# A change to a kernel

A Trainium2 kernel in raw Bass. Each change is traced through the code before it is run; then its result is given, and at the end why.

## The inputs

The reference program's inputs, by name, type and shape:

~~~text
x: float32 [4, 512, 512]
ctx_1024: float32 [4, 512, 256]
L0_xattn_Wq: float32 [128, 256]
L0_xattn_bq: float32 [128]
L0_xattn_Wk: float32 [128, 256]
L0_xattn_bk: float32 [128]
L0_ffn_w1: float32 [2048, 512]
L0_ffn_b1: float32 [2048]
L0_ffn_w2: float32 [512, 2048]
L0_ffn_b2: float32 [512]
~~~

## The kernel

This version passes the check below. Parts that the changes do not touch are left out, as marked.

~~~python
from contextlib import ExitStack
import concourse.bass as bass
from concourse import mybir
from concourse.alu_op_type import AluOpType as ALU
ACT = mybir.ActivationFunctionType
AX = mybir.AxisListType
F32 = mybir.dt.float32
F16 = mybir.dt.float16
U8 = mybir.dt.uint8
I32 = mybir.dt.int32
LN_SCALE = 2.0 ** 10
PROB_SCALE = 2.0 ** 15
HIDDEN_TOP = 2.0 ** 14
LN_EPS = 1e-5
QUANT_EPS = 1e-8
WARM_UP = 10
WARM_UP_2 = 4
ROUND = 1.5 * 2.0 ** 23
def xattn_ffn(nc, x, ctx_in, Wq, bq, Wk, bk, w1, b1, w2, b2, out):
    B, L, D = x.shape
    C = ctx_in.shape[2]
    H = Wq.shape[0]
    F = w1.shape[0]
    P = 128
    NT = L // P
    NC = C // P
    ND = D // P
    NF = F // P
    Q = 4
    R = P // Q
    NCH = 8
    WN = F * D // P
    CH = WN // NCH
    GROUPS = NF // 4
    EARLY = 2
    LAST = B - 1
    B1, W1, W2 = 0, 1, 2
    assert ctx_in.shape[1] == L and D == L and H == P and D == ND * P and B == 4
    with ExitStack() as stack:
        def sb(name, shape, dt=F32):
            return stack.enter_context(nc.sbuf_tensor(name, shape, dt))
        def sem(name):
            return stack.enter_context(nc.semaphore(name))
        x_sb = sb("x_sb", [P, B, NT, D])
        w1_raw = sb("w1_raw", [P, NF, D])
        w2_raw = sb("w2_raw", [P, ND, F])
        w1T = sb("w1T", [P, NF, ND, P], F16)
        x2T = sb("x2T", [P, 2, 2, 2, ND, L // 2], F16)
        gT_hi = sb("gT_hi", [P, NF, L], F16)
        gT_lo = sb("gT_lo", [P, NF, L], F16)
        xn = sb("xn", [P, NT, D])
# ... lines 52 to 58 left out
        WT = sb("WT", [P, 2, NC, H])
        abs_out = sb("abs_out", [P, CH], U8)
        b2_sb = sb("b2_sb", [P, D])
        ident = sb("ident", [P, P])
# ... lines 63 to 91 left out
        ST = 2 * NT * D
        w1_stage = w1_flat[:, WN // 2:WN].bitcast(F16).rearrange("p (n v m) -> p n v m", v=2, m=NT * D)
        w2_stage = w2_flat.bitcast(F16).rearrange("p (n v m) -> p n v m", v=2, m=NT * D)
        lo_stage = gT_lo[:].rearrange("p k t -> p (k t)").rearrange("p (n v m) -> p n v m", v=2, m=NT * D)
        w2_ternary = w1_stage[:, 0].rearrange("p v m -> p (v m)").rearrange("p (n c) -> p n c", c=CH)
        N_TERNARY = 4
        def x2_stage(b):
            return lo_stage[:, 0] if b == 0 else w1_stage[:, b % 2]
        def xn_stage(b):
            return w2_stage[:, 0]
        def probs_stage(b):
            return w2_stage[:, 1]
        def stage_tile(stage, v, t):
            return stage[:, v].rearrange("p (j t m) -> p t j m", j=ND, t=NT)[:, t]
        def x2_stage_tile(b, v, t):
            return x2_stage(b)[:, v].rearrange("p (h j t m) -> p h t j m", h=2, j=ND, t=NT // 2)[:, t // 2, t % 2]
        def by_blocks(tile):
            return tile.rearrange("p (j m) -> p j m", j=ND)
        turned = [w1T[:].rearrange("p k j f -> p (k j f)"), gT_hi[:].rearrange("p k t -> p (k t)"),
                  w2_flat.bitcast(F16)[:, 2 * ST:4 * ST]]
        def turned_half(b, n):
            return turned[min(b, EARLY)][:, n * ST:(n + 1) * ST].rearrange("p (v j t) -> p v j t", v=2, j=ND)
        def xnT(b):
            return turned_half(b, 0)
        def probsT(b):
            return turned_half(b, 1)
        ps_t = [stack.enter_context(nc.psum_tensor(f"ps_t{i}", [P, L], F32)) for i in range(4)]
        ps_e = [stack.enter_context(nc.psum_tensor(f"ps_e{i}", [P, L], F32)) for i in range(4)]
        W_here, b1_here, bqk_here, ctx_here = sem("W_here"), sem("b1_here"), sem("bqk_here"), sem("ctx_here")
        x_here = [sem(f"x_here{b}") for b in range(B)]
        w_here = [[sem(f"w{m + 1}_here{h}") for h in range(2)] for m in range(2)]
        b2_here, out_done = sem("b2_here"), sem("out_done")
        w1T_here = [sem(f"w1T_here{c}") for c in range(NCH)]
        w2T_here = [sem(f"w2T_here{c}") for c in range(NCH)]
        x2T_here = [sem(f"x2T_here{b}") for b in range(B)]
        xnT_here = [sem(f"xnT_here{b}") for b in range(EARLY, B)]
        probsT_here = [sem(f"probsT_here{b}") for b in range(EARLY, B)]
        ident_zero, ident_done = sem("ident_zero"), sem("ident_done")
        rstd_done, xn_done = sem("rstd_done"), sem("xn_done")
        rstd2_done, x2n_done = sem("rstd2_done"), sem("x2n_done")
# ... lines 132 to 137 left out
        WT_done, qkT_done, exp_done, abs_done = sem("WT_done"), sem("qkT_done"), sem("exp_done"), sem("abs_done")
        probsT_hi_done, xnT_hi_done = sem("probsT_hi_done"), sem("xnT_hi_done")
        x2_hi_done, xn_hi_done, probs_hi_done = sem("x2_hi_done"), sem("xn_hi_done"), sem("probs_hi_done")
# ... lines 141 to 147 left out
        max_done, inv_done, x2_done, y_done = sem("max_done"), sem("inv_done"), sem("x2_done"), sem("y_done")
        abs_row_done, total_read, inv_scale_done = sem("abs_row_done"), sem("total_read"), sem("inv_scale_done")
        tern_done = sem("tern_done")
        bound_step, h_scale_done = sem("bound_step"), sem("h_scale_done")
        x2_lo_done, xn_lo_done, probs_lo_done = sem("x2_lo_done"), sem("xn_lo_done"), sem("probs_lo_done")
        bank_read = [sem(f"bank_read{j}") for j in range(4)]
        N_PROBS0, N_XN1, N_PROBS1 = 0, 1, 2
        def n_hidden(b, g):
            return 3 + GROUPS * b + g
        def xn_bank(b, j):
            return ps_e[j] if b == 0 else ps_t[j]
        def qk_bank(b, s):
            return ps_t[s] if b in (1, EARLY) else ps_e[s]
        def scores_bank(b, t):
            return ps_e[t] if b <= EARLY else ps_e[t % 2]
        def chunk_source(m, c):
            if m == 0:
                return w1_flat[:, c * CH:(c + 1) * CH]
            return w2_raw[:, :, 2 * P * c:2 * P * (c + 1)]
        def chunk_whole(m, c):
            src = chunk_source(m, c)
            if m == 0:
                return src.bitcast(F16)[:, 0:CH]
            return src.bitcast(F16)[:, :, 0:2 * P]
        HALVES = (slice(0, D // 2), slice(D // 2, D))
        LAST_BANKS = (ps_e[3], ps_e[0])
        def y_bank(b, t):
            return ps_e[t] if b == 0 else ps_e[2 + t % 2]
        def attn_bank(b, t):
            return ps_e[t] if b < EARLY else ps_e[t % 2]
# ... lines 178 to 180 left out
        w_views = [w1.rearrange("(k p) d -> p k d", p=P), w2.rearrange("(j p) f -> p j f", p=P)]
        b1_view = b1.rearrange("(k c) -> k c", k=NF)
        raws = [w1_raw, w2_raw]
        block = stack.enter_context(nc.Block())
        @block.sync
        def _(sp):
            def load_ctx(b):
                if b:
                    sp.wait_ge(ctxT_ready, b)
                for q in range(Q):
                    sp.dma_start(ctx_sb[q * R:(q + 1) * R], ctx_view[b, q]).then_inc(ctx_here, 16)
            def load_x(b):
                sp.dma_start(x_sb[:, b], x_tiles[b]).then_inc(x_here[b], 16)
            def load_w(m, h):
                n = raws[m].shape[1] // 4
                for i in (2 * h, 2 * h + 1):
                    sp.dma_start(raws[m][:, i * n:(i + 1) * n, :], w_views[m][:, i * n:(i + 1) * n, :]).then_inc(w_here[m][h], 16)
            def turn(dst, stage, v, here):
                sp.dma_start_transpose(dst[:, v].rearrange("p j (t k) -> p (j t) k", t=NT), stage[:, v]).then_inc(here, 16)
            def turn_x2(b):
                if b >= 2:
                    sp.wait_ge(hidden_ready, NF * (b - 1))
                for v, done in enumerate((x2_hi_done, x2_lo_done)):
                    sp.wait_ge(done, NT * (b + 1))
                    sp.dma_start_transpose(x2T[:, b % 2, v].rearrange("p h j (t k) -> p (h j t) k", k=P),
                                           x2_stage(b)[:, v]).then_inc(x2T_here[b], 16)
            def turn_first_x2(h):
                for v, done in enumerate((x2_hi_done, x2_lo_done)):
                    sp.wait_ge(done, NT // 2 * (h + 1))
                    sp.dma_start_transpose(x2T[:, 0, v, h].rearrange("p j (t k) -> p (j t) k", k=P),
                                           x2_stage(0)[:, v, h * NT * D // 2:(h + 1) * NT * D // 2]).then_inc(x2T_here[0], 16)
            def turn_xn(b):
                if b > EARLY:
                    sp.wait_ge(attn_ready, NT * b)
                sp.wait_ge(xn_hi_done, NT * (b - EARLY + 1))
                turn(xnT(b), xn_stage(b), 0, xnT_here[b - EARLY])
                sp.wait_ge(xn_lo_done, NT * (b - EARLY + 1))
                turn(xnT(b), xn_stage(b), 1, xnT_here[b - EARLY])
            def turn_probs(b):
                sp.wait_ge(probs_hi_done, NT * (b - EARLY + 1))
                turn(probsT(b), probs_stage(b), 0, probsT_here[b - EARLY])
                sp.wait_ge(probs_lo_done, NT * (b - EARLY + 1))
                turn(probsT(b), probs_stage(b), 1, probsT_here[b - EARLY])
            def turn_w1(c):
                sp.wait_ge(tern_done, c + 1)
                sp.dma_start_transpose(w1T[:, 2 * c:2 * c + 2].rearrange("p k j f -> p (k j) f"),
                                       chunk_whole(0, c)).then_inc(w1T_here[c], 16)
            def turn_w2(c):
                if c == 0:
                    for n in range(NCH // 2):
                        sp.wait_ge(w1T_here[n], 16)
                sp.wait_ge(tern_done, NCH + c + 1)
                sp.dma_start_transpose(w2T[:, 2 * c:2 * c + 2].rearrange("p k (j e) -> p (k j) e", j=ND),
                                       w2_ternary[:, c % N_TERNARY]).then_inc(w2T_here[c], 16)
            def store(b, tiles=range(NT)):
                for t in tiles:
                    sp.wait_ge(y_done, NT * b + t + 1)
                    sp.dma_start(out_tiles[b, :, t], x_sb[:, b, t]).then_inc(out_done, 16)
            load_ctx(0)
            load_x(0)
            sp.dma_start(bqk[:, 0:1], bq.rearrange("(p a) -> p a", a=1)).then_inc(bqk_here, 16)
            sp.dma_start(bqk[:, 1:2], bk.rearrange("(p a) -> p a", a=1)).then_inc(bqk_here, 16)
            load_ctx(1)
            load_x(1)
            load_w(0, 0)
            load_w(0, 1)
            load_w(1, 0)
            load_w(1, 1)
            load_ctx(2)
            sp.dma_start(b2_sb[:], b2.rearrange("(a d) -> a d", a=1).to_broadcast([P, D])).then_inc(b2_here, 16)
            load_x(2)
            load_x(3)
            turn_first_x2(0)
            turn_w1(0)
            turn_first_x2(1)
            for c in range(1, NCH):
                turn_w1(c)
            load_ctx(3)
            for c in range(NCH):
                turn_w2(c)
            turn_x2(1)
            turn_xn(2)
# ... lines 263 to 276 left out
        def _(pool):
            def inverse_std(c, ve, r, step, n, done):
                pool.wait_ge(step, 2 * n + 2)
                nc.gpsimd.tensor_tensor(r[:, c], ve[:, c], minus_half[:, c], ALU.pow).then_inc(done, 1)
                pool.wait_ge(done, n + 1)
            def layernorm(b):
                inverse_std(slice(0, NT), var_eps, rstd, ln_step, b, rstd_done)
                if 0 < b <= EARLY:
                    pool.wait_ge(xnT_ready, ND * b)
                elif b > EARLY:
                    pool.wait_ge(xn_hi_done, NT * (b - EARLY))
                    pool.wait_ge(xn_lo_done, NT * (b - EARLY))
                for t in range(NT):
                    nc.gpsimd.tensor_scalar(xn[:, t], x_sb[:, b, t], neg_mean[:, t:t + 1], rstd[:, t:t + 1],
                                            ALU.add, ALU.mult).then_inc(xn_done, 1)
            def layernorm2(b, tiles=range(NT), step=None):
                inverse_std(slice(tiles[0], tiles[-1] + 1), var_eps2, rstd2, ln2_step, b + 1 if step is None else step,
                            rstd2_done)
                if b:
                    pool.wait_ge(x2_hi_done, NT * b)
                    pool.wait_ge(x2_lo_done, NT * b)
                else:
                    pool.wait_ge(WT_ready, 1)
                for t in tiles:
                    nc.gpsimd.tensor_scalar(x2n[:, t], x_sb[:, b, t], neg_mean2[:, t:t + 1], rstd2[:, t:t + 1],
                                            ALU.add, ALU.mult).then_inc(x2n_done, 1)
            def normalise_probs(b):
                for t in range(NT):
                    pool.wait_ge(inv_done, NT * b + t + 1)
                    nc.gpsimd.tensor_scalar(probs[:, t], probs[:, t], row_inv[:, t:t + 1], PROB_SCALE,
                                            ALU.mult, ALU.mult).then_inc(probs_done, 1)
            def add_b2(b):
                if b == 0:
                    pool.wait_ge(b2_here, 16)
                for t in range(NT):
                    pool.wait_ge(x2n_done, NT * b + t + 1)
                    nc.gpsimd.tensor_tensor(x_sb[:, b, t], x_sb[:, b, t], b2_sb[:], ALU.add).then_inc(b2_added, 1)
            def round_weights(m):
                pool.wait_ge(inv_scale_done, m + 1)
                for c in range(NCH):
                    src = chunk_source(m, c)
                    nc.gpsimd.tensor_scalar(src, src, inv_scale[:, m:m + 1], ROUND, ALU.mult,
                                            ALU.add).then_inc(scaled, 1)
                    pool.wait_ge(scaled, NCH * m + c + 1)
                    nc.gpsimd.tensor_scalar(chunk_whole(m, c), src, -ROUND, 1.0, ALU.add,
                                            ALU.mult).then_inc(rounded, 1)
            nc.gpsimd.memset(ident[:], 0.0).then_inc(ident_zero, 1)
            pool.wait_ge(ident_zero, 1)
            nc.gpsimd.affine_select(out=ident[:], in_=ident[:], compare_op=ALU.not_equal, fill=1.0, base=0,
                                    pattern=[[-1, P]], channel_multiplier=1).then_inc(ident_done, 1)
            pool.wait_ge(minus_half_done, 1)
            layernorm(0)
            normalise_probs(0)
            layernorm(1)
            normalise_probs(1)
            layernorm2(0, range(0, 2), 0)
            layernorm2(0, range(2, NT), 1)
            round_weights(0)
            round_weights(1)
# ... lines 336 to 347 left out
        def _(pe):
            def warm_up(times):
                for _ in range(times):
                    nc.tensor.matmul(ps_e[0][:], gT_lo[:, 0, 0:P], gT_lo[:, 0], start=True, stop=True)
            def project(b, free):
                pe.wait_ge(ctxT_ready, b + 1)
                for s in range(2):
                    free(s)
                    for k in range(NC):
                        mm = nc.tensor.matmul(qk_bank(b, s)[:], WT[:, s, k], ctxT[:, k], start=(k == 0),
                                              stop=(k == NC - 1))
                    mm.then_inc(qk_ready, 1)
            def scores(b, tiles, free):
                pe.wait_ge(qkT_done, 2 * b + 2)
                for t in tiles:
                    free(t)
                    nc.tensor.matmul(scores_bank(b, t)[:], qkT[:, 0, t * P:(t + 1) * P], qkT[:, 1], start=True,
                                     stop=True).then_inc(scores_ready, 1)
            def turn_xn(b):
                pe.wait_ge(xn_done, NT * b + NT)
                for j in range(ND):
                    if b:
                        pe.wait_ge(bank_read[j], N_XN1)
                    else:
                        pe.wait_ge(exp_done, j + 1)
                    for t in range(NT):
                        mm = nc.tensor.transpose(xn_bank(b, j)[:, t * P:(t + 1) * P], xn[:, t, j * P:(j + 1) * P], ident[:])
                    mm.then_inc(xnT_ready, 1)
            def turn_probs(b):
                pe.wait_ge(probs_done, NT * b + NT)
                for j in range(NT):
                    if b:
                        pe.wait_ge(bank_read[j], N_PROBS1)
                    elif j < 2:
                        pe.wait_ge(qkT_done, 2 + j + 1)
                    elif j == 3:
                        pe.wait_ge(total_read, B1 + 1)
                    for t in range(NT):
                        mm = nc.tensor.transpose(ps_t[j][:, t * P:(t + 1) * P], probs[:, t, j * P:(j + 1) * P], ident[:])
                    mm.then_inc(probsT_ready, 1)
            def total(m, bank):
                pe.wait_ge(ones_done, 1)
                pe.wait_ge(abs_row_done, m + 1)
                nc.tensor.matmul(bank[:, 0:1], ones[:], abs_row[:, m:m + 1], start=True, stop=True).then_inc(total_ready, 1)
            def attend(b, free, tiles):
                for t in tiles:
                    free(t)
                    for n, (u, v) in enumerate(((0, 0), (1, 0), (0, 1))):
                        for j in range(NT):
                            if t == 0 and b < EARLY:
                                if n == 0 and j == 0:
                                    pe.wait_ge(xnT_hi_done, ND * b + ND)
                                if n == 0:
                                    pe.wait_ge(probsT_hi_done, NT * b + j + 1)
                                if n == 1 and b == 0:
                                    pe.wait_ge(xn0_read, j + 1)
                                if n == 1 and b == 1:
                                    pe.wait_ge(bank_read[j], N_XN1 + 1)
                                if n == 2:
                                    pe.wait_ge(bank_read[j], (N_PROBS1 if b else N_PROBS0) + 1)
                            if t == 0 and b >= EARLY and n == 0 and j == 0:
                                pe.wait_ge(xnT_here[b - EARLY], 32)
                                pe.wait_ge(probsT_here[b - EARLY], 32)
                            mm = nc.tensor.matmul(attn_bank(b, t)[:], xnT(b)[:, u, j, t * P:(t + 1) * P],
                                                  probsT(b)[:, v, j], start=(n == 0 and j == 0),
                                                  stop=(n == 2 and j == NT - 1))
                    mm.then_inc(attn_ready, 1)
            def hidden(b, g):
                if g == 0:
                    pe.wait_ge(x2T_here[b], 32 if b else 64)
                for t in range(4):
                    if b == 0 and t % 2 == 0:
                        pe.wait_ge(w1T_here[2 * g + t // 2], 16)
                    if b == 0 and g == 0 and t == 3:
                        pe.wait_ge(total_read, W2 + 1)
                    pe.wait_ge(bank_read[t], n_hidden(b, g))
                    k = g * 4 + t
                    for v in range(2):
                        for j in range(ND):
                            mm = nc.tensor.matmul(ps_t[t][:], w1T[:, k, j], x2T[:, b % 2, v, :, j],
                                                  start=(v == 0 and j == 0), stop=(v == 1 and j == ND - 1))
                    mm.then_inc(hidden_ready, 1)
            def first_output():
                for k in range(NF):
                    if k % 2 == 0:
                        pe.wait_ge(w2T_here[k // 2], 16)
                    pe.wait_ge(bank_read[k % 4], n_hidden(0, k // 4) + 1)
                    for t in range(NT):
                        if k == 0:
                            pe.wait_ge(exp_done, NT * EARLY + t + 1)
                        for part in (gT_hi, gT_lo):
                            mm = nc.tensor.matmul(y_bank(0, t)[:], part[:, k, t * P:(t + 1) * P], w2T[:, k],
                                                  start=(k == 0 and part is gT_hi), stop=(k == NF - 1 and part is gT_lo))
                        if k == NF - 1:
                            mm.then_inc(y_ready, 1)
            def output(b, t):
                pe.wait_ge(y_done, NT * b + t - 1)
# ... lines 445 to 473 left out
            def free(t):
                if t == 3:
                    pe.wait_ge(b1_col_done, 1)
            scores(0, range(NT), free)
            project(1, lambda k: None)
            turn_xn(0)
            turn_probs(0)
            scores(1, range(NT), lambda t: pe.wait_ge(xn0_read, t + 1))
            turn_xn(1)
            attend(0, lambda t: pe.wait_ge(exp_done, NT + t + 1), [0, 1])
            turn_probs(1)
            attend(0, lambda t: pe.wait_ge(exp_done, NT + t + 1), [2, 3])
            pe.wait_ge(bank_read[3], N_PROBS1 + 1)
            total(W1, ps_t[3])
            attend(1, lambda t: pe.wait_ge(x2_done, t + 1), range(3))
            project(2, lambda s: pe.wait_ge(bank_read[s], N_PROBS1 + 1))
            attend(1, lambda t: pe.wait_ge(x2_done, t + 1), [3])
            pe.wait_ge(total_read, W1 + 1)
            total(W2, ps_t[3])
            scores(2, range(NT), lambda t: pe.wait_ge(x2_done, NT + t + 1))
            def scores_free(b):
                def free(t):
                    if t >= 2:
                        pe.wait_ge(exp_done, NT * b + t - 1)
                return free
            def attend_free(b):
                def free(t):
                    if b == EARLY and t < 2:
                        pe.wait_ge(y_done, t + 1)
                    elif t < 2:
                        pe.wait_ge(exp_done, NT * b + t + 3)
                    else:
                        pe.wait_ge(x2_done, NT * b + t - 1)
                return free
            for g in range(GROUPS):
                hidden(0, g)
            first_output()
            for b in (1, 2):
# ... lines 512 to 541 left out
        def _(act):
            def copy_qk(b):
                for s in range(2):
                    act.wait_ge(qk_ready, 2 * b + s + 1)
                    nc.scalar.activation(qkT[:, s], qk_bank(b, s)[:], ACT.Identity,
                                         bias=bqk[:, s:s + 1]).then_inc(qkT_done, 1)
            def exps(b, tiles=range(NT)):
                for t in tiles:
                    act.wait_ge(max_done, NT * b + t + 1)
                    nc.scalar.activation(probs[:, t], scores_bank(b, t)[:], ACT.Exp, bias=row_max[:, t:t + 1],
                                         accum_out=row_sum[:, t:t + 1]).then_inc(exp_done, 1)
            def high_turned_probs(b):
                for j in range(NT):
                    act.wait_ge(probsT_ready, NT * b + j + 1)
                    nc.scalar.copy(probsT(b)[:, 0, j], ps_t[j][:]).then_inc(probsT_hi_done, 1)
            def high_turned_xn(b):
                for j in range(ND):
                    act.wait_ge(xnT_ready, ND * b + j + 1)
                    nc.scalar.copy(xnT(b)[:, 0, j], xn_bank(b, j)[:]).then_inc(xnT_hi_done, 1)
            def high_x2(b, tiles=range(NT)):
                if b == 1:
                    act.wait_ge(w1T_here[6], 16)
                    act.wait_ge(w1T_here[7], 16)
                elif b == 2:
                    for n in range(N_TERNARY):
                        act.wait_ge(w2T_here[NCH - 1 - n], 16)
                elif b == 3:
                    act.wait_ge(x2T_here[1], 32)
                for t in tiles:
                    act.wait_ge(x2n_done, NT * b + t + 1)
                    nc.scalar.copy(x2_stage_tile(b, 0, t), by_blocks(x2n[:, t])).then_inc(x2_hi_done, 1)
            def high_xn(b):
                if b == EARLY:
                    act.wait_ge(tern_done, 2 * NCH)
                else:
                    act.wait_ge(xnT_here[0], 32)
                    act.wait_ge(probsT_here[0], 32)
                for t in range(NT):
                    act.wait_ge(xn_done, NT * b + t + 1)
                    nc.scalar.copy(stage_tile(xn_stage(b), 0, t), by_blocks(xn[:, t])).then_inc(xn_hi_done, 1)
            def high_probs(b):
                for t in range(NT):
                    act.wait_ge(probs_done, NT * b + t + 1)
                    nc.scalar.copy(stage_tile(probs_stage(b), 0, t), by_blocks(probs[:, t])).then_inc(probs_hi_done, 1)
            def sum_abs(m, chunks):
                flat = raws[m][:].rearrange("p a b -> p (a b)")
                for c in chunks:
                    if c % (NCH // 2) == 0:
                        act.wait_ge(w_here[m][c // (NCH // 2)], 16 * 2)
                    if m or c:
                        act.wait_ge(abs_done, NCH * m + c)
                    nc.scalar.activation(abs_out[:], flat[:, c * CH:(c + 1) * CH], ACT.Abs,
                                         accum_out=abs_sum[:, m, c:c + 1]).then_inc(abs_done, 1)
            def gelus(b, g):
                for pair in range(2):
                    for t in (2 * pair, 2 * pair + 1):
                        k = 4 * g + t
                        act.wait_ge(hidden_ready, NF * b + k + 1)
                        nc.scalar.activation(ps_t[t][:], ps_t[t][:], ACT.Gelu, scale=1.0 / LN_SCALE,
                                             bias=b1_col[:, k:k + 1]).then_inc(gelu_done, 1)
                    for t in (2 * pair, 2 * pair + 1):
                        k = 4 * g + t
                        act.wait_ge(gelu_done, NF * b + k + 1)
                        nc.scalar.activation(gT_hi[:, k], ps_t[t][:], ACT.Identity,
                                             scale=h_scale[:, 0:1]).then_inc(gT_hi_done, 1)
# ... lines 607 to 616 left out
            high_turned_probs(0)
            sum_abs(0, (0, 1))
            exps(1)
            high_turned_xn(1)
            sum_abs(0, (2, 3, 4, 5))
            high_turned_probs(1)
            sum_abs(0, (6, 7))
            high_x2(0, (0, 1))
            sum_abs(1, (0, 1, 2))
            high_x2(0, (2, 3))
            sum_abs(1, range(3, 7))
            copy_qk(2)
            sum_abs(1, (7,))
            exps(2)
            act.wait_ge(h_scale_done, 1)
            for g in range(GROUPS):
                gelus(0, g)
# ... lines 634 to 650 left out
        def _(dve):
            def turn_ctx(b):
                dve.wait_ge(ctx_here, 16 * Q * (b + 1))
                if b:
                    dve.wait_ge(qk_ready, 2 * b)
                nc.vector.transpose(ctxT[:].rearrange("p k (tb r) -> p tb k r", r=R),
                                    ctx_sb[:].rearrange("p tb (c k) -> p tb k c", c=R)).then_inc(ctxT_ready, 1)
            def low_turned_probs(b, tiles=range(NT)):
                for j in tiles:
                    dve.wait_ge(probsT_hi_done, NT * b + j + 1)
                    nc.vector.tensor_tensor(probsT(b)[:, 1, j], ps_t[j][:], probsT(b)[:, 0, j],
                                            ALU.subtract).then_inc(bank_read[j], 1)
            def low_turned_xn(b):
                for j in range(ND):
                    dve.wait_ge(xnT_hi_done, ND * b + j + 1)
                    nc.vector.tensor_tensor(xnT(b)[:, 1, j], xn_bank(b, j)[:], xnT(b)[:, 0, j],
                                            ALU.subtract).then_inc(bank_read[j] if b else xn0_read, 1)
            def low_x2(b, tiles=range(NT)):
                if b == 3:
                    dve.wait_ge(x2T_here[1], 32)
                for t in tiles:
                    dve.wait_ge(x2_hi_done, NT * b + t + 1)
                    nc.vector.tensor_tensor(x2_stage_tile(b, 1, t), by_blocks(x2n[:, t]),
                                            x2_stage_tile(b, 0, t), ALU.subtract).then_inc(x2_lo_done, 1)
            def low_xn(b):
                if b > EARLY:
                    dve.wait_ge(xnT_here[0], 32)
                    dve.wait_ge(probsT_here[0], 32)
                for t in range(NT):
                    dve.wait_ge(xn_hi_done, NT * (b - EARLY) + t + 1)
                    nc.vector.tensor_tensor(stage_tile(xn_stage(b), 1, t), by_blocks(xn[:, t]),
                                            stage_tile(xn_stage(b), 0, t), ALU.subtract).then_inc(xn_lo_done, 1)
            def low_probs(b):
                for t in range(NT):
                    dve.wait_ge(probs_hi_done, NT * (b - EARLY) + t + 1)
                    nc.vector.tensor_tensor(stage_tile(probs_stage(b), 1, t), by_blocks(probs[:, t]),
                                            stage_tile(probs_stage(b), 0, t), ALU.subtract).then_inc(probs_lo_done, 1)
            def maximum(b, t):
                dve.wait_ge(scores_ready, NT * b + t + 1)
                nc.vector.tensor_reduce(row_max[:, t:t + 1], scores_bank(b, t)[:], AX.X, ALU.max,
                                        negate=True).then_inc(max_done, 1)
            def inverse(b, t):
                dve.wait_ge(exp_done, NT * b + t + 1)
                nc.vector.reciprocal(row_inv[:, t:t + 1], row_sum[:, t:t + 1]).then_inc(inv_done, 1)
            def scaled_moments(c, mv_t, ve, nm, step):
                nc.vector.tensor_scalar(ve[:, c], mv_t[:, c, 1], LN_EPS, LN_SCALE ** -2, ALU.add, ALU.mult).then_inc(step, 1)
                nc.vector.tensor_scalar(nm[:, c], mv_t[:, c, 0], -1.0, None, ALU.mult).then_inc(step, 1)
# ... lines 698 to 708 left out
            def residual(b, t):
                dve.wait_ge(attn_ready, NT * b + t + 1)
                nc.vector.scalar_tensor_tensor(out=x_sb[:, b, t], in0=attn_bank(b, t)[:],
                                               scalar=1.0 / (LN_SCALE * PROB_SCALE), in1=x_sb[:, b, t],
                                               op0=ALU.mult, op1=ALU.add).then_inc(x2_done, 1)
            def moments2(b, t):
                dve.wait_ge(x2_done, NT * b + t + 1)
                nc.vector.bn_stats(stats2[:, t], x_sb[:, b, t]).then_inc(stats2_done, 1)
            def aggregate2(b, tiles=range(NT)):
                for t in tiles:
                    dve.wait_ge(stats2_done, NT * b + t + 1)
                    nc.vector.bn_aggr(mv2[:, t], stats2[:, t]).then_inc(mv2_done, 1)
                c = slice(tiles[0], tiles[-1] + 1)
                if b:
                    dve.wait_ge(x2n_done, NT * b)
                dve.wait_ge(mv2_done, NT * b + c.stop)
                scaled_moments(c, mv2, var_eps2, neg_mean2, ln2_step)
            def abs_rows(m):
                dve.wait_ge(abs_done, NCH * m)
                nc.vector.tensor_reduce(abs_row[:, m:m + 1], abs_sum[:, m - 1], AX.X, ALU.add).then_inc(abs_row_done, 1)
            def quantiser_scale(m, bank):
                dve.wait_ge(total_ready, m + 1)
                nc.vector.tensor_scalar(scale[:, m - 1:m], bank[:, 0:1], 1.0 / (F * D), QUANT_EPS,
                                        ALU.mult, ALU.max).then_inc(total_read, 1)
                dve.wait_ge(total_read, m + 1)
                nc.vector.reciprocal(inv_scale[:, m - 1:m], scale[:, m - 1:m]).then_inc(inv_scale_done, 1)
# ... lines 735 to 753 left out
            def quantise(m, c):
                n = NCH * m + c
                dve.wait_ge(rounded, n + 1)
                whole = chunk_whole(m, c)
                if m == 0:
                    out_t, in_t = whole, whole
                else:
                    if c == 0:
                        for i in range(NCH // 2, NCH):
                            dve.wait_ge(w1T_here[i], 16)
                    if c >= N_TERNARY:
                        dve.wait_ge(w2T_here[c - N_TERNARY], 16)
                    out_t = w2_ternary[:, c % N_TERNARY].rearrange("p (k j f) -> p k j f", k=2, j=ND)
                    in_t = whole.rearrange("p j (k f) -> p k j f", k=2)
                nc.vector.tensor_scalar(out_t, in_t, -1.0, 1.0, ALU.max, ALU.min).then_inc(tern_done, 1)
            def low_gelus(b, tiles):
                for k in tiles:
                    t = k % 4
                    dve.wait_ge(gT_hi_done, NF * b + k + 1)
                    nc.vector.scalar_tensor_tensor(out=gT_lo[:, k], in0=ps_t[t][:], scalar=h_scale[:, 0:1],
                                                   in1=gT_hi[:, k], op0=ALU.mult, op1=ALU.subtract).then_inc(bank_read[t], 1)
            def result(b, t):
                dve.wait_ge(y_ready, NT * b + t + 1)
                dve.wait_ge(b2_added, NT * b + t + 1)
                nc.vector.scalar_tensor_tensor(out=x_sb[:, b, t], in0=y_bank(b, t)[:],
                                               scalar=h_unscale[:, 0:1], in1=x_sb[:, b, t],
                                               op0=ALU.mult, op1=ALU.add).then_inc(y_done, 1)
# ... lines 781 to 801 left out
            maximum(1, 3)
            for t in range(1, NT):
                inverse(1, t)
            low_turned_xn(1)
            residual(0, 0)
            moments2(0, 0)
            residual(0, 1)
            moments2(0, 1)
            aggregate2(0, (0, 1))
            low_turned_probs(1)
            residual(0, 2)
            moments2(0, 2)
            abs_rows(W1)
            residual(0, 3)
            moments2(0, 3)
            aggregate2(0, (2, 3))
            quantiser_scale(W1, ps_t[3])
            low_x2(0, (0, 1))
            turn_ctx(2)
            residual(1, 0)
            low_x2(0, (2, 3))
            quantise(0, 0)
            residual(1, 1)
            quantise(0, 1)
            residual(1, 2)
            quantise(0, 2)
            abs_rows(W2)
            residual(1, 3)
            quantise(0, 3)
            maximum(2, 0)
            maximum(2, 1)
            quantiser_scale(W2, ps_t[3])
            maximum(2, 2)
            maximum(2, 3)
            quantise(0, 4)
            for t in range(NT):
                inverse(2, t)
            quantise(0, 5)
            moments2(1, 0)
            moments2(1, 1)
            quantise(0, 6)
            low_gelus(0, (0, 1))
            quantise(0, 7)
            low_gelus(0, (2, 3))
            low_gelus(0, (4, 5))
            quantise(1, 0)
            low_gelus(0, (6, 7))
            quantise(1, 1)
# ... lines 850 to 925 left out
_INS = ["x", "ctx_1024", "L0_xattn_Wq", "L0_xattn_bq", "L0_xattn_Wk", "L0_xattn_bk",
        "L0_ffn_w1", "L0_ffn_b1", "L0_ffn_w2", "L0_ffn_b2"]
def kernel(**inputs):
# ... lines 929 to 933 left out
    for name in _INS:
        a = np.ascontiguousarray(inputs[name])
        arrays[f"in_{name}"] = a
        args.append(nc.dram_tensor(f"in_{name}", a.shape, mybir.dt.from_np(a.dtype), kind="ExternalInput").ap())
    shape = arrays["in_x"].shape
    out = nc.dram_tensor("out", shape, F32, kind="ExternalOutput").ap()
# ... lines 940 to 943 left out
~~~

## The check

Each version is built for the chip and then run in the instruction-level simulator with its race detector on. The run must end, and the outputs must be finite and agree with the reference within bounds. A version can fail by a data race, a semaphore race, a deadlock, NaN or inf, wrong values, a read of memory that it has not written, or a refusal by the build. The simulator fills memory that was never written with NaN and refuses most reads of bytes that still belong to an earlier tile.

## Change 1, to the kernel above

~~~diff
--- before.py
+++ after.py
@@ -33,6 +33,7 @@
     CH = WN // NCH
     GROUPS = NF // 4
     EARLY = 2
+    BY_PE = 1
     LAST = B - 1
     B1, W1, W2 = 0, 1, 2
     assert ctx_in.shape[1] == L and D == L and H == P and D == ND * P and B == 4
@@ -98,8 +99,12 @@
         def x2_stage(b):
             return lo_stage[:, 0] if b == 0 else w1_stage[:, b % 2]
         def xn_stage(b):
+            if b < EARLY:
+                return x2T[:, 1].rearrange("p v h j t -> p v (h j t)")
             return w2_stage[:, 0]
         def probs_stage(b):
+            if b < EARLY:
+                return lo_stage[:, 1]
             return w2_stage[:, 1]
         def stage_tile(stage, v, t):
             return stage[:, v].rearrange("p (j t m) -> p t j m", j=ND, t=NT)[:, t]
@@ -124,8 +129,8 @@
         w1T_here = [sem(f"w1T_here{c}") for c in range(NCH)]
         w2T_here = [sem(f"w2T_here{c}") for c in range(NCH)]
         x2T_here = [sem(f"x2T_here{b}") for b in range(B)]
-        xnT_here = [sem(f"xnT_here{b}") for b in range(EARLY, B)]
-        probsT_here = [sem(f"probsT_here{b}") for b in range(EARLY, B)]
+        xnT_here = [sem(f"xnT_here{b}") for b in range(BY_PE, B)]
+        probsT_here = [sem(f"probsT_here{b}") for b in range(BY_PE, B)]
         ident_zero, ident_done = sem("ident_zero"), sem("ident_done")
         rstd_done, xn_done = sem("rstd_done"), sem("xn_done")
         rstd2_done, x2n_done = sem("rstd2_done"), sem("x2n_done")
@@ -151,11 +156,9 @@
         bound_step, h_scale_done = sem("bound_step"), sem("h_scale_done")
         x2_lo_done, xn_lo_done, probs_lo_done = sem("x2_lo_done"), sem("xn_lo_done"), sem("probs_lo_done")
         bank_read = [sem(f"bank_read{j}") for j in range(4)]
-        N_PROBS0, N_XN1, N_PROBS1 = 0, 1, 2
+        N_PROBS0 = 0
         def n_hidden(b, g):
-            return 3 + GROUPS * b + g
-        def xn_bank(b, j):
-            return ps_e[j] if b == 0 else ps_t[j]
+            return 1 + GROUPS * b + g
         def qk_bank(b, s):
             return ps_t[s] if b in (1, EARLY) else ps_e[s]
         def scores_bank(b, t):
@@ -191,10 +194,10 @@
                     sp.dma_start(ctx_sb[q * R:(q + 1) * R], ctx_view[b, q]).then_inc(ctx_here, 16)
             def load_x(b):
                 sp.dma_start(x_sb[:, b], x_tiles[b]).then_inc(x_here[b], 16)
-            def load_w(m, h):
-                n = raws[m].shape[1] // 4
+            def load_w1(h):
+                n = NF // 4
                 for i in (2 * h, 2 * h + 1):
-                    sp.dma_start(raws[m][:, i * n:(i + 1) * n, :], w_views[m][:, i * n:(i + 1) * n, :]).then_inc(w_here[m][h], 16)
+                    sp.dma_start(w1_raw[:, i * n:(i + 1) * n], w_views[0][:, i * n:(i + 1) * n]).then_inc(w_here[0][h], 16)
             def turn(dst, stage, v, here):
                 sp.dma_start_transpose(dst[:, v].rearrange("p j (t k) -> p (j t) k", t=NT), stage[:, v]).then_inc(here, 16)
             def turn_x2(b):
@@ -212,15 +215,15 @@
             def turn_xn(b):
                 if b > EARLY:
                     sp.wait_ge(attn_ready, NT * b)
-                sp.wait_ge(xn_hi_done, NT * (b - EARLY + 1))
-                turn(xnT(b), xn_stage(b), 0, xnT_here[b - EARLY])
-                sp.wait_ge(xn_lo_done, NT * (b - EARLY + 1))
-                turn(xnT(b), xn_stage(b), 1, xnT_here[b - EARLY])
+                sp.wait_ge(xn_hi_done, NT * (b - BY_PE + 1))
+                turn(xnT(b), xn_stage(b), 0, xnT_here[b - BY_PE])
+                sp.wait_ge(xn_lo_done, NT * (b - BY_PE + 1))
+                turn(xnT(b), xn_stage(b), 1, xnT_here[b - BY_PE])
             def turn_probs(b):
-                sp.wait_ge(probs_hi_done, NT * (b - EARLY + 1))
-                turn(probsT(b), probs_stage(b), 0, probsT_here[b - EARLY])
-                sp.wait_ge(probs_lo_done, NT * (b - EARLY + 1))
-                turn(probsT(b), probs_stage(b), 1, probsT_here[b - EARLY])
+                sp.wait_ge(probs_hi_done, NT * (b - BY_PE + 1))
+                turn(probsT(b), probs_stage(b), 0, probsT_here[b - BY_PE])
+                sp.wait_ge(probs_lo_done, NT * (b - BY_PE + 1))
+                turn(probsT(b), probs_stage(b), 1, probsT_here[b - BY_PE])
             def turn_w1(c):
                 sp.wait_ge(tern_done, c + 1)
                 sp.dma_start_transpose(w1T[:, 2 * c:2 * c + 2].rearrange("p k j f -> p (k j) f"),
@@ -242,20 +245,20 @@
             sp.dma_start(bqk[:, 1:2], bk.rearrange("(p a) -> p a", a=1)).then_inc(bqk_here, 16)
             load_ctx(1)
             load_x(1)
-            load_w(0, 0)
-            load_w(0, 1)
-            load_w(1, 0)
-            load_w(1, 1)
+            load_w1(0)
+            load_w1(1)
             load_ctx(2)
-            sp.dma_start(b2_sb[:], b2.rearrange("(a d) -> a d", a=1).to_broadcast([P, D])).then_inc(b2_here, 16)
-            load_x(2)
-            load_x(3)
+            turn_xn(1)
+            turn_probs(1)
             turn_first_x2(0)
             turn_w1(0)
             turn_first_x2(1)
             for c in range(1, NCH):
                 turn_w1(c)
             load_ctx(3)
+            sp.dma_start(b2_sb[:], b2.rearrange("(a d) -> a d", a=1).to_broadcast([P, D])).then_inc(b2_here, 16)
+            load_x(2)
+            load_x(3)
             for c in range(NCH):
                 turn_w2(c)
             turn_x2(1)
@@ -281,11 +284,11 @@
                 pool.wait_ge(done, n + 1)
             def layernorm(b):
                 inverse_std(slice(0, NT), var_eps, rstd, ln_step, b, rstd_done)
-                if 0 < b <= EARLY:
+                if 0 < b <= BY_PE:
                     pool.wait_ge(xnT_ready, ND * b)
-                elif b > EARLY:
-                    pool.wait_ge(xn_hi_done, NT * (b - EARLY))
-                    pool.wait_ge(xn_lo_done, NT * (b - EARLY))
+                elif b > BY_PE:
+                    pool.wait_ge(xn_hi_done, NT * (b - BY_PE))
+                    pool.wait_ge(xn_lo_done, NT * (b - BY_PE))
                 for t in range(NT):
                     nc.gpsimd.tensor_scalar(xn[:, t], x_sb[:, b, t], neg_mean[:, t:t + 1], rstd[:, t:t + 1],
                                             ALU.add, ALU.mult).then_inc(xn_done, 1)
@@ -320,6 +323,9 @@
                     pool.wait_ge(scaled, NCH * m + c + 1)
                     nc.gpsimd.tensor_scalar(chunk_whole(m, c), src, -ROUND, 1.0, ALU.add,
                                             ALU.mult).then_inc(rounded, 1)
+            def load_w2():
+                for j in range(ND):
+                    pool.dma_start(w2_raw[:, j], w_views[1][:, j]).then_inc(w_here[1][j // 2], 16)
             nc.gpsimd.memset(ident[:], 0.0).then_inc(ident_zero, 1)
             pool.wait_ge(ident_zero, 1)
             nc.gpsimd.affine_select(out=ident[:], in_=ident[:], compare_op=ALU.not_equal, fill=1.0, base=0,
@@ -329,6 +335,7 @@
             normalise_probs(0)
             layernorm(1)
             normalise_probs(1)
+            load_w2()
             layernorm2(0, range(0, 2), 0)
             layernorm2(0, range(2, NT), 1)
             round_weights(0)
@@ -366,19 +373,14 @@
             def turn_xn(b):
                 pe.wait_ge(xn_done, NT * b + NT)
                 for j in range(ND):
-                    if b:
-                        pe.wait_ge(bank_read[j], N_XN1)
-                    else:
-                        pe.wait_ge(exp_done, j + 1)
+                    pe.wait_ge(exp_done, j + 1)
                     for t in range(NT):
-                        mm = nc.tensor.transpose(xn_bank(b, j)[:, t * P:(t + 1) * P], xn[:, t, j * P:(j + 1) * P], ident[:])
+                        mm = nc.tensor.transpose(ps_e[j][:, t * P:(t + 1) * P], xn[:, t, j * P:(j + 1) * P], ident[:])
                     mm.then_inc(xnT_ready, 1)
             def turn_probs(b):
                 pe.wait_ge(probs_done, NT * b + NT)
                 for j in range(NT):
-                    if b:
-                        pe.wait_ge(bank_read[j], N_PROBS1)
-                    elif j < 2:
+                    if j < 2:
                         pe.wait_ge(qkT_done, 2 + j + 1)
                     elif j == 3:
                         pe.wait_ge(total_read, B1 + 1)
@@ -394,20 +396,18 @@
                     free(t)
                     for n, (u, v) in enumerate(((0, 0), (1, 0), (0, 1))):
                         for j in range(NT):
-                            if t == 0 and b < EARLY:
+                            if t == 0 and b < BY_PE:
                                 if n == 0 and j == 0:
                                     pe.wait_ge(xnT_hi_done, ND * b + ND)
                                 if n == 0:
                                     pe.wait_ge(probsT_hi_done, NT * b + j + 1)
-                                if n == 1 and b == 0:
+                                if n == 1:
                                     pe.wait_ge(xn0_read, j + 1)
-                                if n == 1 and b == 1:
-                                    pe.wait_ge(bank_read[j], N_XN1 + 1)
                                 if n == 2:
-                                    pe.wait_ge(bank_read[j], (N_PROBS1 if b else N_PROBS0) + 1)
-                            if t == 0 and b >= EARLY and n == 0 and j == 0:
-                                pe.wait_ge(xnT_here[b - EARLY], 32)
-                                pe.wait_ge(probsT_here[b - EARLY], 32)
+                                    pe.wait_ge(bank_read[j], N_PROBS0 + 1)
+                            if t == 0 and b >= BY_PE and n == 0 and j == 0:
+                                pe.wait_ge(xnT_here[b - BY_PE], 32)
+                                pe.wait_ge(probsT_here[b - BY_PE], 32)
                             mm = nc.tensor.matmul(attn_bank(b, t)[:], xnT(b)[:, u, j, t * P:(t + 1) * P],
                                                   probsT(b)[:, v, j], start=(n == 0 and j == 0),
                                                   stop=(n == 2 and j == NT - 1))
@@ -419,7 +419,7 @@
                     if b == 0 and t % 2 == 0:
                         pe.wait_ge(w1T_here[2 * g + t // 2], 16)
                     if b == 0 and g == 0 and t == 3:
-                        pe.wait_ge(total_read, W2 + 1)
+                        pe.wait_ge(total_read, W1 + 1)
                     pe.wait_ge(bank_read[t], n_hidden(b, g))
                     k = g * 4 + t
                     for v in range(2):
@@ -434,7 +434,9 @@
                     pe.wait_ge(bank_read[k % 4], n_hidden(0, k // 4) + 1)
                     for t in range(NT):
                         if k == 0:
-                            pe.wait_ge(exp_done, NT * EARLY + t + 1)
+                            pe.wait_ge(x2_done, NT + t + 1)
+                            if t == 3:
+                                pe.wait_ge(total_read, W2 + 1)
                         for part in (gT_hi, gT_lo):
                             mm = nc.tensor.matmul(y_bank(0, t)[:], part[:, k, t * P:(t + 1) * P], w2T[:, k],
                                                   start=(k == 0 and part is gT_hi), stop=(k == NF - 1 and part is gT_lo))
@@ -479,18 +481,12 @@
             turn_xn(0)
             turn_probs(0)
             scores(1, range(NT), lambda t: pe.wait_ge(xn0_read, t + 1))
-            turn_xn(1)
-            attend(0, lambda t: pe.wait_ge(exp_done, NT + t + 1), [0, 1])
-            turn_probs(1)
-            attend(0, lambda t: pe.wait_ge(exp_done, NT + t + 1), [2, 3])
-            pe.wait_ge(bank_read[3], N_PROBS1 + 1)
+            attend(0, lambda t: pe.wait_ge(exp_done, NT + t + 1), range(NT))
+            project(2, lambda s: pe.wait_ge(bank_read[s], N_PROBS0 + 1))
+            pe.wait_ge(bank_read[3], N_PROBS0 + 1)
             total(W1, ps_t[3])
-            attend(1, lambda t: pe.wait_ge(x2_done, t + 1), range(3))
-            project(2, lambda s: pe.wait_ge(bank_read[s], N_PROBS1 + 1))
-            attend(1, lambda t: pe.wait_ge(x2_done, t + 1), [3])
-            pe.wait_ge(total_read, W1 + 1)
-            total(W2, ps_t[3])
-            scores(2, range(NT), lambda t: pe.wait_ge(x2_done, NT + t + 1))
+            scores(2, range(NT), lambda t: pe.wait_ge(x2_done, t + 1))
+            attend(1, lambda t: pe.wait_ge(exp_done, NT * EARLY + t + 1), range(NT))
             def scores_free(b):
                 def free(t):
                     if t >= 2:
@@ -505,7 +501,10 @@
                     else:
                         pe.wait_ge(x2_done, NT * b + t - 1)
                 return free
-            for g in range(GROUPS):
+            hidden(0, 0)
+            pe.wait_ge(x2_done, 2 * NT)
+            total(W2, ps_e[3])
+            for g in range(1, GROUPS):
                 hidden(0, g)
             first_output()
             for b in (1, 2):
@@ -557,7 +556,7 @@
             def high_turned_xn(b):
                 for j in range(ND):
                     act.wait_ge(xnT_ready, ND * b + j + 1)
-                    nc.scalar.copy(xnT(b)[:, 0, j], xn_bank(b, j)[:]).then_inc(xnT_hi_done, 1)
+                    nc.scalar.copy(xnT(b)[:, 0, j], ps_e[j][:]).then_inc(xnT_hi_done, 1)
             def high_x2(b, tiles=range(NT)):
                 if b == 1:
                     act.wait_ge(w1T_here[6], 16)
@@ -573,9 +572,9 @@
             def high_xn(b):
                 if b == EARLY:
                     act.wait_ge(tern_done, 2 * NCH)
-                else:
-                    act.wait_ge(xnT_here[0], 32)
-                    act.wait_ge(probsT_here[0], 32)
+                elif b > EARLY:
+                    act.wait_ge(xnT_here[b - 1 - BY_PE], 32)
+                    act.wait_ge(probsT_here[b - 1 - BY_PE], 32)
                 for t in range(NT):
                     act.wait_ge(xn_done, NT * b + t + 1)
                     nc.scalar.copy(stage_tile(xn_stage(b), 0, t), by_blocks(xn[:, t])).then_inc(xn_hi_done, 1)
@@ -617,17 +616,15 @@
             high_turned_probs(0)
             sum_abs(0, (0, 1))
             exps(1)
-            high_turned_xn(1)
-            sum_abs(0, (2, 3, 4, 5))
-            high_turned_probs(1)
+            high_xn(1)
+            high_probs(1)
+            sum_abs(0, range(2, 6))
+            copy_qk(2)
             sum_abs(0, (6, 7))
             high_x2(0, (0, 1))
-            sum_abs(1, (0, 1, 2))
+            exps(2)
             high_x2(0, (2, 3))
-            sum_abs(1, range(3, 7))
-            copy_qk(2)
-            sum_abs(1, (7,))
-            exps(2)
+            sum_abs(1, range(NCH))
             act.wait_ge(h_scale_done, 1)
             for g in range(GROUPS):
                 gelus(0, g)
@@ -663,7 +660,7 @@
             def low_turned_xn(b):
                 for j in range(ND):
                     dve.wait_ge(xnT_hi_done, ND * b + j + 1)
-                    nc.vector.tensor_tensor(xnT(b)[:, 1, j], xn_bank(b, j)[:], xnT(b)[:, 0, j],
+                    nc.vector.tensor_tensor(xnT(b)[:, 1, j], ps_e[j][:], xnT(b)[:, 0, j],
                                             ALU.subtract).then_inc(bank_read[j] if b else xn0_read, 1)
             def low_x2(b, tiles=range(NT)):
                 if b == 3:
@@ -674,15 +671,15 @@
                                             x2_stage_tile(b, 0, t), ALU.subtract).then_inc(x2_lo_done, 1)
             def low_xn(b):
                 if b > EARLY:
-                    dve.wait_ge(xnT_here[0], 32)
-                    dve.wait_ge(probsT_here[0], 32)
+                    dve.wait_ge(xnT_here[b - 1 - BY_PE], 32)
+                    dve.wait_ge(probsT_here[b - 1 - BY_PE], 32)
                 for t in range(NT):
-                    dve.wait_ge(xn_hi_done, NT * (b - EARLY) + t + 1)
+                    dve.wait_ge(xn_hi_done, NT * (b - BY_PE) + t + 1)
                     nc.vector.tensor_tensor(stage_tile(xn_stage(b), 1, t), by_blocks(xn[:, t]),
                                             stage_tile(xn_stage(b), 0, t), ALU.subtract).then_inc(xn_lo_done, 1)
             def low_probs(b):
                 for t in range(NT):
-                    dve.wait_ge(probs_hi_done, NT * (b - EARLY) + t + 1)
+                    dve.wait_ge(probs_hi_done, NT * (b - BY_PE) + t + 1)
                     nc.vector.tensor_tensor(stage_tile(probs_stage(b), 1, t), by_blocks(probs[:, t]),
                                             stage_tile(probs_stage(b), 0, t), ALU.subtract).then_inc(probs_lo_done, 1)
             def maximum(b, t):
@@ -802,40 +799,39 @@
             maximum(1, 3)
             for t in range(1, NT):
                 inverse(1, t)
-            low_turned_xn(1)
+            turn_ctx(2)
             residual(0, 0)
             moments2(0, 0)
+            low_xn(1)
             residual(0, 1)
             moments2(0, 1)
             aggregate2(0, (0, 1))
-            low_turned_probs(1)
+            low_probs(1)
             residual(0, 2)
             moments2(0, 2)
-            abs_rows(W1)
             residual(0, 3)
             moments2(0, 3)
             aggregate2(0, (2, 3))
+            abs_rows(W1)
+            maximum(2, 0)
+            maximum(2, 1)
             quantiser_scale(W1, ps_t[3])
+            maximum(2, 2)
+            maximum(2, 3)
             low_x2(0, (0, 1))
-            turn_ctx(2)
+            low_x2(0, (2, 3))
+            for t in range(NT):
+                inverse(2, t)
             residual(1, 0)
-            low_x2(0, (2, 3))
             quantise(0, 0)
             residual(1, 1)
             quantise(0, 1)
             residual(1, 2)
             quantise(0, 2)
-            abs_rows(W2)
             residual(1, 3)
             quantise(0, 3)
-            maximum(2, 0)
-            maximum(2, 1)
-            quantiser_scale(W2, ps_t[3])
-            maximum(2, 2)
-            maximum(2, 3)
             quantise(0, 4)
-            for t in range(NT):
-                inverse(2, t)
+            abs_rows(W2)
             quantise(0, 5)
             moments2(1, 0)
             moments2(1, 1)
@@ -843,6 +839,7 @@
             low_gelus(0, (0, 1))
             quantise(0, 7)
             low_gelus(0, (2, 3))
+            quantiser_scale(W2, ps_e[3])
             low_gelus(0, (4, 5))
             quantise(1, 0)
             low_gelus(0, (6, 7))
~~~

### Trace

1. The diff in order.
   - `BY_PE = 1` is new. Batch 1 gets stages `x2T[:, 1]` (xn) and `lo_stage[:, 1]` (probs).
   - `xnT_here`, `probsT_here` gain one entry each. `n_hidden` starts at 1 instead of 3. `xn_bank` goes.
   - SP: only w1 is loaded there; `turn_xn(1)`, `turn_probs(1)` are added; b2, x(2), x(3) move behind the w1 turns.
   - Pool: `layernorm` waits are re-indexed; `load_w2` is added.
   - PE: batch 1's transposes go; `project(2)`, `scores(2)` precede `attend(1)`; `total(W2)` moves to `ps_e[3]` after `hidden(0, 0)`; `first_output` waits change.
   - ACT: `high_xn(1)`, `high_probs(1)` replace the PSUM copies; the order changes.
   - DVE: `low_xn(1)`, `low_probs(1)` are added; the order changes.

2. Shapes. NCH = 8 chunks turn two k each, so NF = 16, with ND = NT = 4 and L = D = 512; ST = 4096. `x2T[:, 1]` is [P, 2, 2, 4, 256], so its view is [P, 2, 2048], as `stage_tile` needs. `gT_lo` holds 8192 halves, so `lo_stage[:, 1]` is k = 8..15. The turned copies go to `turned[1]` = `gT_hi`, the former place. Two-byte data, SBUF destination and the SP queue suit the transpose, and all transposes stay in one stream.

3. Can the stages be overwritten while their transposes read? `low_gelus(0)` writes `gT_lo[:, 8..15]` after `gT_hi_done`, which follows `hidden`, which on PE follows `attend(1)` with `pe.wait_ge(probsT_here[b - BY_PE], 32)`, index 0. `turn_x2(1)` writes `x2T[:, 1]` after `x2_hi_done` 8, which follows x2n(1), `residual(1)` and so `attend(1)`, which waited for `xnT_here[0]` 32. Both full counts are seen first. `warm_up` reads only `gT_lo[:, 0]`, outside `lo_stage[:, 1]`.

4. Staging counts. Batch 1 raises `xn_hi_done`, `xn_lo_done`, `probs_hi_done`, `probs_lo_done` to 4, batch 2 to 8, batch 3 to 12. `turn_xn(1)` waits 4, `turn_xn(3)` waits 12; `low_xn(2)` starts at 5. `layernorm(2)` waits 4 of both xn counts, so xn(1) has been read; `layernorm(3)` waits 8. `high_xn(3)` waits entry 3-1-1 = 1, batch 2, which is the stage it reuses.

5. Does `exps(2)` overwrite `probs` while DVE reads it? PE's reading of probs(1) is gone; `low_probs(1)` reads on DVE. `exps(2)` waits `max_done` 9 and up, from `maximum(2, t)`, later than `low_probs(1)` in DVE's strict FIFO queue and with many waited instructions between. `inverse(2, t)` rewrites `row_inv` after `low_probs(1)` saw `probs_hi_done`, hence after Pool's `probs_done` 8. `maximum(2, t)` rewrites `row_max` after `inverse(1, t)` waited for the exps that read it. These reuses are ordered.

6. Banks `ps_t`. `bank_read[j]` is now 1 after `low_turned_probs(0)`. `project(2)` takes `ps_t[0]`, `ps_t[1]` after `bank_read[s]` 1. `total(W1)` takes `ps_t[3]` after `bank_read[3]` 1. `hidden(0, 0)` waits only `bank_read[t]` 1; could it hit ACT's reading of project(2)? `scores(2)` waited `qkT_done` 6 earlier on PE. For t = 3 it waits `total_read` 2, the W1 read. Group 3 waits 4, and after batch 0 the count is 5 = `n_hidden(1, 0)`. `first_output` at k = 15 waits 5, agreeing.

7. Banks `ps_e`. `attend(0)` waits exp 5..8; `scores(2)` waits `x2_done` 1..4, when `residual(0, t)` has read; `attend(1)` waits exp 9..12, each after its `maximum`. `total(W2)` on `ps_e[3]` waits `x2_done` 8. `first_output` waits `x2_done` 5..8, and at t = 3 `total_read` 3. The removed `exp_done` wait is subsumed, since `attend(1)` already waited for it. The Trainium skill's PSUM page makes any two engines in one bank and quadrant an error; here each change of owner has its semaphore.

8. `copy_qk(2)` rewrites `qkT` after `qk_ready` 5; `project(2)` follows `scores(1)` on PE, and the skill's TensorE page has matmuls finishing in program order. `turn_ctx(2)` waits `qk_ready` 4, so project(1) has read `ctxT`.

9. Deadlock, front part. DVE: `turn_ctx(2)`, residual(0) and the lows need ACT's `exps(1)`, `high_xn(1)`, `high_probs(1)` and Pool's `layernorm(1)`, `normalise_probs(1)`, all earlier. ACT's `copy_qk(2)` needs `project(2)`, which needs only that ctx turn and `attend(0)`. Its 6, 7 sums then let `abs_rows(W1)` run, PE issues `total(W1)`, then `scores(2)`. `high_x2(0, (0, 1))` needs the first `aggregate2`, ahead of `low_probs(1)`. `exps(2)` needs the four maxima, which precede `low_x2`; `high_x2(0, (2, 3))` follows on ACT and releases `low_x2(0, (2, 3))`. No cycle.

10. Deadlock, back part. `residual(1, 0)` needs `attend(1)`, with exps(2) and SP's turns of batch 1, placed before the x2 turns. `quantise(0, 0)` needs inv_scale 1, already written. `abs_rows(W2)` needs ACT's `sum_abs(1)`, ahead of `h_scale_done`. `hidden(0, 0)` needs `w1T_here[0]`, `[1]` and x2T 64. DVE's first four `low_gelus` need only group 0; `quantiser_scale(W2)` then meets `total_ready` 3, and k = 4 is issued after it. `quantise(1, 0)` needs inv_scale 2, just produced. `turn_w1(0)` overwrites `w1T`, the batch 0 operands, after `quantise(0, 0)`, behind `residual(0, 3)`; `attend(0)` is finished by then.

11. `load_w2` issues four plain GpSimd loads, no cast, j = 0, 1 to `w_here[1][0]` and 2, 3 to `[1][1]`: 32 each, the wait in `sum_abs`. `w_views[1][:, j]` matches `w2_raw[:, j]`, [128, 2048]. Rounding writes `w2_raw` only after the sums over it. The old SP load had no wait either, so no earlier tenant is indicated.

12. Late loads. b2 and x(2) now follow `turn_w1(7)`, hence `quantise(0, 7)`. `add_b2(0)` is not printed before `round_weights(1)`, and SP reaches the b2 load without it. The DVE calls of `moments` for batch 2 are in left-out lines; a call before `quantise(0, 7)` would hang, but none stands in the printed run from `maximum(1, 3)` to `quantise(1, 1)`. The h_scale producer is likewise out of sight and its unprinted caller is not changed.

13. Weighing: no fault was found on the printed lines. The riskiest new access is the batch 1 stage in `x2T[:, 1]` and `gT_lo`, closed by `pe.wait_ge(xnT_here[b - BY_PE], 32)` and its probs twin before `hidden`. The remaining doubt is an unseen early reader of x(2), a hang. The forecast is a pass.

Verdict before the run: it passes the check (chance of passing: 83 in 100).

### Result

The version passed the check. It also gave the right result on a Trainium2 chip.

## Why change 1 passed

A near version deadlocked:

~~~text
DeadlockException: Deadlock detected!
simulate(): machine quiescent with 22 timeline(s) still parked — deadlock:
  core 0 I-2037: parked on SemWait { wait: SyncWait { sync_type: semaphore, id: 134, ant_name: Some("xnT_here1"), wait_mode: sem_ge_imm, wait_value: Some(32), wait_reg: None }, receive_overhead_ns: 4 }
  core 0 I-244: parked on SemWait { wait: SyncWait { sync_type: semaphore, id: 174, ant_name: Some("ln2_step"), wait_mode: sem_ge_imm, wait_value: Some(2), wait_reg: None }, receive_overhead_ns: 35 }
[cut]
~~~

From that version to this one:

~~~diff
--- before.py
+++ after.py
@@ -573,7 +573,7 @@
                 if b == EARLY:
                     act.wait_ge(tern_done, 2 * NCH)
-                else:
-                    act.wait_ge(xnT_here[0], 32)
-                    act.wait_ge(probsT_here[0], 32)
+                elif b > EARLY:
+                    act.wait_ge(xnT_here[b - 1 - BY_PE], 32)
+                    act.wait_ge(probsT_here[b - 1 - BY_PE], 32)
                 for t in range(NT):
                     act.wait_ge(xn_done, NT * b + t + 1)
@@ -672,6 +672,6 @@
             def low_xn(b):
                 if b > EARLY:
-                    dve.wait_ge(xnT_here[0], 32)
-                    dve.wait_ge(probsT_here[0], 32)
+                    dve.wait_ge(xnT_here[b - 1 - BY_PE], 32)
+                    dve.wait_ge(probsT_here[b - 1 - BY_PE], 32)
                 for t in range(NT):
                     dve.wait_ge(xn_hi_done, NT * (b - BY_PE) + t + 1)
~~~

The easiest place to break was the first wait of `high_xn(1)` on ACT. With `BY_PE = 1` the list starts a batch earlier, so `xnT_here[0]` is now `xnT_here1`, counted by batch 1's own transposes. SP's `turn_xn(1)` issues them only after `xn_hi_done` reaches 4, which only `high_xn(1)` can raise.

The near version's `else:` caught b = 1 and waited for `xnT_here[0]` at 32 before the first copy, so ACT waited on its own result. The passing `elif b > EARLY:` gives batch 1 no such wait, and batch 1's stage has no earlier transposes to protect.

The message fits: I-2037 is parked on `xnT_here1` at 32, likely ACT's wait (no engine is named, and PE's `attend(1)` has the same wait). I-244 waits for `ln2_step` 2: Pool's `layernorm2(0, range(0, 2), 0)`, fed by `aggregate2(0, (0, 1))`, which on DVE stands behind `low_xn(1)`, likely starved of `xn_hi_done`.

The same hunk's `b - 1 - BY_PE` makes b = 3 wait for batch 2's transposes, entry 1; with entry 0 the wait would have been for batch 1 (not run).

The rule comes from the code: a wait must not precede the increment that its signaller needs.

The trace in hindsight. Steps 4 and 9 decided the forecast. Step 4 recounted the indices rightly: `high_xn(3)` waits entry 3-1-1 = 1, batch 2. Step 9 found no cycle but listed `high_xn(1)` without quoting `elif b > EARLY:`, the line that lets batch 1 start without waiting on its own transposes; the closing was right, the riskiest line was not tested. Step 13 named the later reuse of the batch 1 stages as the riskiest access instead.

Step 12 left open an unseen early `moments` for batch 2 and the h_scale producer, both resting on left-out lines. The pass settles that neither hangs.

To carry over. When a list of semaphores is re-based so that one more batch takes a staged path, run each stage writer for that first batch: check that its reuse wait, if it has one, does not name its own transposes.
